# A change to a kernel

A Trainium2 kernel in raw Bass for eight cores. Each change is traced through the code before it is run; then its result is given, and at the end why.

## The inputs

The reference program's inputs, by name, type and shape, before any split over the cores:

~~~text
L0_attn_x: float32 [8, 2048, 2048]
L0_attn_Wq: float32 [2048, 2048]
L0_attn_Wk: float32 [2048, 2048]
L0_attn_Wv: float32 [2048, 2048]
L0_attn_Wg: float32 [2048, 16]
L0_attn_bg: float32 [16]
L0_attn_Wo: float32 [2048, 2048]
L0_attn_bo: float32 [2048]
L0_ffn_wq_gate: int32 [5632, 2048]
L0_ffn_s_gate: float32 [5632]
L0_ffn_wq_up: int32 [5632, 2048]
L0_ffn_s_up: float32 [5632]
L0_ffn_wq_down: int32 [2048, 5632]
L0_ffn_s_down: float32 [2048]
~~~

## The kernel

This version passes the check below. Parts that the changes do not touch are left out, as marked.

~~~python
import contextlib
import numpy as np
import concourse.bass as bass
import concourse.mybir as mybir
from concourse.bass_utils import run_bass_kernel_spmd
F32 = mybir.dt.float32
BF16 = mybir.dt.bfloat16
I32 = mybir.dt.int32
F16 = mybir.dt.float16
AF = mybir.ActivationFunctionType
ALU = mybir.AluOpType
E_LO = float(np.float64(0.0005) / 0.9995)
# ... lines 13 to 15 left out
L, DM, FH, H = 2048, 2048, 5632, 16
NC = L // 128
KT = DM // 128
HG, NG = 4, 4
SEQ = [(g, b * 4 + i) for b in range(4) for g in (0, 1) for i in range(4)]
SEQ += [(g, c) for g in (2, 3) for c in range(NC)]
NU = len(SEQ)
# ... lines 23 to 39 stand in the diff
        return nc.dram_tensor(name, shape, dt, kind=kind).ap()
    x_h = ext("x", [L, DM], F32)
    xT_h = ext("xT", [DM, L], F32)
    w_h = {p: ext("w" + p, [NG, 128, KT * 512], F32) for p in "qkv"}
    wg_h = ext("wg", [128, KT * H], F32)
# ... lines 45 to 51 stand in the diff
    sd_h = ext("sd", [128, DT], F32)
    rope_h = ext("rope", [L, 128], F32)
# ... lines 54 to 60 stand in the diff
    t1k, t2k, t1q, t2q = [at(n, 128, 512, F32, BASE + 81920 + i * 2048) for i, n in
                          enumerate(("t1k", "t2k", "t1q", "t2q"))]
    xnT = at("xnT", 128, KT * L, F16, R1)
    xb = [at("xb0", 128, DM, F32, YT + 8192), at("xb1", 128, DM, F32, W_SLOT[5])]
    xnb = at("xnb", 128, DM, F16, BASE + 90112)
    ys = [at(f"ys{i}", 128, HG * 512, BF16, YT + i * 4096) for i in range(4)]
    yto = [at(f"yto{i}", 128, HG * L, BF16, W_SLOT[i]) for i in range(3)]
    cur = [WB]
    def work(name, parts, cols, dt, nbytes):
        t = at(name, parts, cols, dt, cur[0])
        cur[0] += (nbytes + 15) // 16 * 16
        assert cur[0] <= 229344, name
        return t
# ... lines 74 to 87 left out
    rope = [work(f"rope{i}", 128, 128, F32, 512) for i in range(2)]
    lnp = [work(f"lnp{i}", 128, 4, F32, 16) for i in range(2)]
    dens = work("dens", 128, HG, F32, 16)
    rden = work("rden", 128, HG, F32, 16)
    bg_sb = work("bg_sb", H, 1, F32, 4)
    nbg = work("nbg", H, 1, F32, 4)
# ... lines 94 to 99 stand in the diff
    bscr = at("bscr", 16, 128, F32, cur[0])
    sg_sb = work("sg_sb", 128, FKT, F32, FKT * 4)
    su_sb = work("su_sb", 128, FKT, F32, FKT * 4)
    sd_sb = work("sd_sb", 128, DT, F32, DT * 4)
    bo_sb = work("bo_sb", 128, DT, F32, DT * 4)
# ... lines 105 to 119 stand in the diff
        return cnt(u, (NC - 1,))
    def n_smul(u):
        return cnt(u, (0, NC - 1))
    def before(u):
        kept = [i for i in range(u) if SEQ[i][0] % 2 == SEQ[u][0] % 2 and SEQ[i][1] < NC - 1]
# ... lines 125 to 135 left out
    with contextlib.ExitStack() as st:
        def sem(name):
            return st.enter_context(nc.semaphore(name))
        def sems(name, n):
            return [sem(f"{name}{i}") for i in range(n)]
        pb = [st.enter_context(nc.psum_tensor(f"pb{i}", [128, 512], F32)) for i in range(8)]
        pbh = [p[:].bitcast(BF16) for p in pb]
        pbx = [p[:].bitcast(F16) for p in pb]
        iota_done, eps_ve, const_ve, nbg_ve = sem("iota_done"), sem("eps_ve"), sem("const_ve"), sem("nbg_ve")
        small_in, bg_in, wg_in = sem("small_in"), sem("bg_in"), sem("wg_in")
        x_in, rope_in = sems("x_in", 2), sems("rope_in", 2)
        w_in = [sems(f"w_in{i}h", 2) for i in range(6)]
        ln_ve, std_act, xn_act, xt_mm, xnT_act = sem("ln_ve"), sem("std_act"), sem("xn_act"), sem("xt_mm"), sem("xnT_act")
        logit_mm, adec_mm, dec_ve, dec_exp = sem("logit_mm"), sem("adec_mm"), sem("dec_ve"), sem("dec_exp")
        k_mm, q_mm, v_mm = sem("k_mm"), sem("q_mm"), sem("v_mm")
        k_rot, q_rot = sem("k_rot"), sem("q_rot")
        k_add, q_add = sem("k_add"), sem("q_add")
        k_elu, q_elu = sem("k_elu"), sem("q_elu")
        k_fin, q_fin, v_fin = sem("k_fin"), sem("q_fin"), sem("v_fin")
        qkT_mm, qkT_act = sem("qkT_mm"), sem("qkT_act")
        score_mm, masked = sem("score_mm"), sem("masked")
        numer_mm, state_mm = sem("numer_mm"), sem("state_mm")
        den_ve, y_ve, s_add, s_mul, sb_act = sem("den_ve"), sem("y_ve"), sem("s_add"), sem("s_mul"), sem("sb_act")
# ... lines 159 to 171 stand in the diff
            return t[:].rearrange("p (h x j) -> p h x j", h=HG, x=2)
        def yT_cols(k, tb):
            g, a = k // HG, k % HG * 512
            if g == NG - 1:
                return ys[tb][:, a:a + 512]
            return yto[g][:, tb * 2048 + a:tb * 2048 + a + 512]
# ... lines 178 to 186 stand in the diff
                def weights(slot, p, g):
                    for hf in range(2):
                        c0 = hf * 8 * 512
                        e.dma_start(wsl[slot][:, c0:c0 + 4096], w_h[p][g, :, c0:c0 + 4096]
                                    ).then_inc(w_in[slot][hf], 16)
# ... lines 192 to 198 left out
                for w in range(NU + 2):
# ... lines 200 to 203 left out
                    if u >= 0 and SEQ[u][1] not in (0, NC - 1):
# ... lines 205 to 208 left out
                        e.tensor_tensor(s3, s3, aC[:, a0:a0 + HG][:, :, None].broadcast_to([128, HG, 129]),
                                        ALU.mult).then_inc(s_mul, 1)
                    if w < NU:
                        e.wait_ge(k_rot, w + 1)
                        e.tensor_tensor(t1k[:], t1k[:], t2k[:], ALU.add).then_inc(k_add, 1)
                        e.wait_ge(q_rot, w + 1)
                        e.tensor_tensor(t1q[:], t1q[:], t2q[:], ALU.add).then_inc(q_add, 1)
# ... lines 216 to 219 left out
                    if w in (27, 31):
# ... lines 221 to 225 left out
                        e.wait_ge(v_mm, w + 1)
                        weights(o + 2, "v", 2 + o // 3)
                    if w == 50:
                        e.wait_ge(xt_mm, 2 * NC)
                        e.dma_start(wob[0][:], wo_h[0, :, :]).then_inc(wo_in[0], 16)
                    if w == NU:
                        e.wait_ge(k_mm, NU)
# ... lines 233 to 252 stand in the diff
                    if t in (2, 3):
                        e.wait_ge(xn_act, t - 1)
                    elif t >= 4:
# ... lines 256 to 272 left out
                for w in range(NU + 2):
# ... lines 274 to 279 left out
                    if u >= 0 and SEQ[u][0] < NG - 1 and SEQ[u][1] % 4 == 3:
                        g, c = SEQ[u]
                        b, _ = block(u)
                        e.wait_ge(yT_act, u + 1)
                        e.dma_start(yt_sp[g, c // 4, :, :], ys[b][:]).then_inc(yt_out[b], 16)
                    if w == 40:
# ... lines 286 to 291 stand in the diff
                        for g in range(NG - 1):
                            e.wait_ge((k_mm, q_mm, v_mm)[g], 3 * NC)
                            e.dma_start(yto[g][:].rearrange("p (b f) -> p b f", b=4),
                                        yt_sp[g, :, :, :].rearrange("b p f -> p b f")).then_inc(yt_in[g], 16)
# ... lines 296 to 339 stand in the diff
                    slot = g % 2 * 3 + i
                    if u:
                        e.wait_ge((k_rot, q_rot, v_fin)[i], u)
                    for k in range(KT):
                        if c == 0 and k % 8 == 0:
                            e.wait_ge(w_in[slot][k // 8], 16 * (g // 2 + 1))
                        mm = e.matmul(pb[i][:], xcols(k, c), wsl[slot][:, k * 512:(k + 1) * 512],
                                      start=(k == 0), stop=(k == KT - 1))
                    mm.then_inc((k_mm, q_mm, v_mm)[i], 1)
                def logits(t, w):
# ... lines 350 to 353 left out
                    e.wait_ge(xnT_act, 2 * (t + 1))
                    for k in range(KT):
                        mm = e.matmul(pb[4][0:H, 0:128], wgb[:, k * H:(k + 1) * H], xcols(k, t),
                                      start=(k == 0), stop=(k == KT - 1))
                    mm.then_inc(logit_mm, 1)
                def decays(t, w):
                    if w >= 2:
                        e.wait_ge(yT_act, w - 1)
# ... lines 362 to 365 left out
                def transpose_x(t, w):
# ... lines 367 to 369 left out
                    if t:
                        e.wait_ge(xnT_act, 2 * t)
# ... lines 372 to 374 left out
                    for hf in range(2):
                        for k in range(8 * hf, 8 * hf + 8):
                            mm = e.transpose(pbx[6 - hf][:, (k % 8) * 128:(k % 8 + 1) * 128],
                                             xnb[:, k * 128:(k + 1) * 128], identx[:])
                        mm.then_inc(xt_mm, 1)
                def transpose_qk(u):
# ... lines 381 to 387 left out
                    for h in range(HG):
                        mm = e.transpose(pbh[3][:, h * 128:(h + 1) * 128], qb[:, h * 128:(h + 1) * 128], ident[:])
                    mm.then_inc(qkT_mm, 1)
                def transpose_y(u):
                    e.wait_ge(y_ve, u + 1)
                    for h in range(HG):
                        mm = e.transpose(pbh[7][:, h * 128:(h + 1) * 128], yb[:, h * 128:(h + 1) * 128], ident[:])
                    mm.then_inc(yT_mm, 1)
                def scores(u, gates):
# ... lines 397 to 401 left out
                    for h in range(HG):
                        mm = e.matmul(pb[4][:, h * 128:(h + 1) * 128],
                                      qkT[:, 512 + h * 128:512 + (h + 1) * 128],
                                      qkT[:, h * 128:(h + 1) * 128], start=True, stop=True)
                    mm.then_inc(score_mm, 1)
                def recur(u, w):
# ... lines 408 to 410 left out
                    if u:
                        e.wait_ge(yT_act, u)
                        e.wait_ge(y_ve, u)
                    for t in at_step(w):
                        e.wait_ge(xnT_act, 2 * (t + 1))
# ... lines 416 to 425 left out
                    for h in range(HG):
# ... lines 427 to 435 left out
                        mm = e.matmul(pb[5][:, h * 128:(h + 1) * 128], a, vb[u % 2][:, h * 128:(h + 1) * 128],
                                      start=(c == 0), stop=True)
                    mm.then_inc(numer_mm, 1)
                    if c == NC - 1:
                        return
                    for h in range(HG):
                        mm = e.matmul(pb[6][:, h * 128:(h + 1) * 128], kb[u % 2][:, h * 128:(h + 1) * 128],
                                      vb[u % 2][:, h * 128:(h + 1) * 128], start=True, stop=True)
                    mm.then_inc(state_mm, 1)
                def out_proj(dt, tb, k0, k1):
                    if k0 == 0:
# ... lines 447 to 452 left out
                        if dt >= 2:
                            e.wait_ge(wo_act, dt * 4 + tb - 7)
                        if dt == 0:
                            if tb == 0:
                                e.wait_ge(k_rot, NU)
                            if tb == 1:
                                e.wait_ge(q_rot, NU)
                            if tb == 3:
                                e.wait_ge(v_fin, NU)
                    for k in range(k0, k1):
                        mm = e.matmul(wo_bank(dt, tb)[:], wob[dt % 4][:, k * 128:(k + 1) * 128], yT_cols(k, tb),
                                      start=(k == 0), stop=(k == KT - 1))
                    if k1 == KT:
                        mm.then_inc(wo_mm, 1)
                for w in range(-1, NU + 2):
                    if 0 <= w < NU:
                        if SEQ[w][0] == 0:
                            e.wait_ge(xnT_act, 2 * (SEQ[w][1] + 1))
# ... lines 471 to 494 left out
                    if w == NU:
                        out_proj(0, 3, 0, 12)
                e.wait_ge(yT_act, NU)
                for tb in range(4):
                    out_proj(0, tb, 12, KT)
# ... lines 500 to 544 stand in the diff
                    b, n = x_buf(t)
                    e.wait_ge(x_in[b], 16 * n)
                    for i in range(4):
# ... lines 548 to 553 left out
                def scale_shift(t):
# ... lines 555 to 560 left out
                    e.tensor_scalar(out=p[:, 1:2], in0=mv[:, 0:1], scalar1=-1.0, scalar2=p[:, 0:1],
                                    op0=ALU.mult, op1=ALU.mult).then_inc(ln_ve, 1)
# ... lines 563 to 572 left out
                def decay_out(t):
                    cs = slice(t * H, (t + 1) * H)
                    e.wait_ge(adec_mm, t + 1)
                    e.tensor_copy(ainv[:, cs], pb[7][:, 400:416]).then_inc(dec_ve, 1)
                    e.tensor_copy(ainv_b[:, cs], pb[7][:, 400:416]).then_inc(dec_ve, 1)
                    e.reciprocal(aC[:, cs], pb[7][:, 416:432]).then_inc(dec_ve, 1)
                def rotate(u, b, t1, t2, rot, mm, fin):
# ... lines 580 to 582 left out
                    e.wait_ge(mm, u + 1)
# ... lines 584 to 590 left out
                    e.tensor_tensor(halves(t2)[:, :, 1, :], p4[:, :, 0, :],
                                    sn[:, None, :].broadcast_to([128, HG, 64]), ALU.mult).then_inc(rot, 1)
                def final_k(u):
# ... lines 594 to 597 left out
                    e.scalar_tensor_tensor(out=kb[u % 2][:], in0=t2k[:], scalar=1.0, in1=t1k[:],
                                           op0=ALU.min, op1=ALU.add).then_inc(k_fin, 1)
                def final_q(u):
# ... lines 601 to 603 left out
                    e.scalar_tensor_tensor(out=qb[:], in0=t2q[:], scalar=1.0, in1=t1q[:],
                                           op0=ALU.min, op1=ALU.add).then_inc(q_fin, 1)
                def final_v(u):
                    g, c = SEQ[u]
                    a0 = c * H + g * HG
                    e.wait_ge(v_mm, u + 1)
# ... lines 610 to 616 left out
                def mask_scores(u):
# ... lines 618 to 621 left out
                    e.tensor_tensor(heads(Am), heads(pb[4]), mask[:, None, :].broadcast_to([128, HG, 128]),
                                    ALU.mult).then_inc(masked, 1)
                def outputs(u):
# ... lines 625 to 627 left out
                    e.scalar_tensor_tensor(out=dens[:], in0=ainv[:, a0:a0 + HG], scalar=ATT_EPS,
                                           in1=pb[7][:, 256:260], op0=ALU.mult, op1=ALU.add).then_inc(den_ve, 1)
# ... lines 630 to 643 left out
                    e.tensor_tensor(heads(yb), heads(pb[5]), rden[:, :, None].broadcast_to([128, HG, 128]),
                                    ALU.mult).then_inc(y_ve, 1)
# ... lines 646 to 648 left out
                    if c == 0:
                        e.tensor_tensor(s3[:, :, 0:128], heads(pb[6]), ac.broadcast_to([128, HG, 128]), ALU.mult
                                        ).then_inc(s_add, 1)
                    else:
# ... lines 653 to 658 stand in the diff
                e.tensor_scalar(out=ident16[:], in0=t1k[0:16, 0:16], scalar1=0.0, scalar2=None, op0=ALU.is_equal)
                e.tensor_scalar(out=mask[:], in0=t1k[:, 0:128], scalar1=-0.5, scalar2=None, op0=ALU.is_gt
                                ).then_inc(const_ve, 1)
# ... lines 662 to 665 left out
                for w in range(-2, NU + 2):
# ... lines 667 to 680 left out
                    if 0 <= w < NU:
                        final_k(w)
                    for t in at_step(w + 1):
                        stats(t)
# ... lines 685 to 734 stand in the diff
                    g, c = SEQ[u]
                    if c:
                        e.wait_ge(s_mul, n_smul(u))
# ... lines 738 to 740 left out
                    e.activation(S_b[g % 2][:], S_f[g % 2][:], AF.Copy).then_inc(sb_act, 1)
                def qk_out(u):
# ... lines 743 to 745 left out
                    e.activation(qkT[:], pbh[3], AF.Copy).then_inc(qkT_act, 1)
                def y_out_(u):
# ... lines 748 to 752 left out
                    e.activation(ys[b][:].rearrange("p (h t) -> p h t", h=HG)[:, :, c % 4 * 128:(c % 4 + 1) * 128],
                                 pbh[7][:, 0:512].rearrange("p (h t) -> p h t", h=HG), AF.Copy
                                 ).then_inc(yT_act, 1)
                def deviation(t):
                    if t == 0:
                        e.wait_ge(eps_ve, 1)
                    e.wait_ge(ln_ve, 7 * t + 5)
                    e.activation(lnp[t % 2][:, 2:3], mv[:, 1:2], AF.Sqrt, bias=lneps[:]).then_inc(std_act, 1)
                def normalise(t):
# ... lines 762 to 764 left out
                    e.activation(xnb[:], xb[x_buf(t)[0]][:], AF.Identity, bias=lnp[t % 2][:, 1:2],
                                 scale=lnp[t % 2][:, 0:1]).then_inc(xn_act, 1)
# ... lines 767 to 795 left out
                e.wait_ge(small_in, 64)
                for dt in range(DT):
                    for tb in range(4):
                        e.wait_ge(wo_mm, dt * 4 + tb + 1)
                        if dt >= 2 and tb == 0:
# ... lines 801 to 819 stand in the diff
    t = np.arange(n, dtype=np.float32)
    freqs = (t[:, None] * inv[None, :]).astype(np.float32)
    cos = np.cos(freqs.astype(np.float64)).astype(np.float32)
    sin = np.sin(freqs.astype(np.float64)).astype(np.float32)
    return np.concatenate([cos, sin], axis=1)
def make_in_maps(x_full, wq, wk, wv, wg, bg, wo, bo, wqg, sg, wqu, su, wqd, sd):
    def f32(a):
        return np.ascontiguousarray(np.asarray(a, np.float32))
    def proj(w):
        return f32(np.asarray(w, np.float32).reshape(KT, 128, NG, 512).transpose(2, 1, 0, 3)
                   ).reshape(NG, 128, KT * 512)
    def stationary(w, nb, kb):
# ... lines 832 to 845 stand in the diff
    return [dict(base, x=f32(x_full[b]), xT=f32(x_full[b].T)) for b in range(x_full.shape[0])]
def kernel(L0_attn_x, L0_attn_Wq, L0_attn_Wk, L0_attn_Wv, L0_attn_Wg, L0_attn_bg,
           L0_attn_Wo, L0_attn_bo, L0_ffn_wq_gate, L0_ffn_s_gate, L0_ffn_wq_up,
           L0_ffn_s_up, L0_ffn_wq_down, L0_ffn_s_down):
    x = np.asarray(L0_attn_x, dtype=np.float32)
# ... lines 851 to 856 left out
~~~

## The check

Each version is built for the chip and then run in the instruction-level simulator with its race detector on. The run must end, and the outputs must be finite and agree with the reference within bounds. A version can fail by a data race, a semaphore race, a deadlock, NaN or inf, wrong values, a read of memory that it has not written, or a refusal by the build. The simulator fills memory that was never written with NaN and refuses most reads of bytes that still belong to an earlier tile.

## Change 1, to the kernel above

~~~diff
--- before.py
+++ after.py
@@ -23,17 +23,21 @@
 T_STEP = [t - 1 if t < 4 else 2 * t - 4 for t in range(NC)]
 DEC = 6
 FKT = FH // 128
-NSP = 21
+NB = FKT
+LH = L // 2
 DT = DM // 128
 BASE = 16512
 R1 = BASE + 94208
 R2 = BASE + 159744
-R3 = BASE + 180224
-R4 = BASE + 202752
+R4 = BASE + 204800
 R5 = BASE + 210944
 WB = BASE + 192512
 W_SLOT = [BASE + i * 16384 for i in range(5)] + [R2]
 YT = BASE + 176128
+RAW = [R2, R2 + 8192, BASE + 184320]
+SUMS = [BASE + 192512, BASE + 198656]
+GSET = [BASE + 151552, BASE + 176128]
+ORDER = (1, 2, 6, 7, 5, 4, 3)
 def build_program():
     nc = bass.Bass("TRN2", target_bir_lowering=False)
     def ext(name, shape, dt, kind="ExternalInput"):
@@ -45,7 +49,7 @@
     bg_h = ext("bg", [H, 1], F32)
     wo_h = ext("wo", [DT, 128, KT * 128], F32)
     bo_h = ext("bo", [128, DT], F32)
-    wgu_h = ext("wgu", [FKT, 128, 2 * KT * 128], I32)
+    wgu_h = ext("wgu", [NB, 128, 4096], I32)
     sg_h = ext("sg", [128, FKT], F32)
     su_h = ext("su", [128, FKT], F32)
     wd_h = ext("wd", [DT, 128, FKT * 128], I32)
@@ -54,7 +58,7 @@
     yT_h = ext("yT", [DM, L], F32, "ExternalOutput")
     yt_sp = ext("yt_sp", [NG - 1, 4, 128, HG * 512], BF16, "Internal")
     s_sp = ext("s_sp", [DT, 128, L], F32, "Internal")
-    gu_sp = ext("gu_sp", [NSP, 128, L], BF16, "Internal")
+    xn_sp = ext("xn_sp", [128, KT * LH], F16, "Internal")
     def at(name, parts, cols, dt, offset):
         return nc.alloc_sbuf_tensor_at(name, [parts, cols], dt, offset=offset, align_bytes=16)
     wsl = [at(f"wsl{i}", 128, KT * 512, BF16, o) for i, o in enumerate(W_SLOT)]
@@ -94,6 +98,7 @@
     bnst = work("bnst", 128, 24, F32, 96)
     mv = work("mv", 128, 2, F32, 8)
     lneps = work("lneps", 128, 1, F32, 4)
+    nzero = work("nzero", 128, 1, F32, 4)
     ident16 = work("ident16", 16, 16, F32, 64)
     wgb = work("wgb", 128, KT * H, BF16, KT * H * 2)
     cur[0] = max(cur[0], R5)
@@ -105,15 +110,16 @@
     wob = [at(f"wob{i}", 128, KT * 128, BF16, o) for i, o in
            enumerate([BASE + 90112] + [W_SLOT[3] + i * 4096 for i in range(3)])]
     sst = [at(f"sst{i}", 128, L, F32, W_SLOT[4] + i * 8192) for i in range(2)]
-    wgu = [at(f"wgu{i}", 128, 2 * KT * 128, F16, R2 + i * 8192) for i in range(2)]
-    stag = at("stag", 128, L, BF16, R2 + 16384)
-    gub = at("gub", 128, (FKT - NSP) * L, BF16, BASE)
-    gul = at("gul", 128, NSP * L, BF16, R1)
-    wdb = [at(f"wdb{i}", 128, FKT * 128, BF16, R3 + i * 11264) for i in range(2)]
-    gs = [at(f"gs{i}", 128, 512, F32, R4 + i * 2048) for i in range(2)]
-    ein_s = at("ein_s", 128, 512, F32, R4)
-    ein_x = at("ein_x", 128, 512, F32, R4 + 2048)
-    eg = [at(f"eg{i}", 128, 512, F32, R4 + 4096 + i * 2048) for i in range(2)]
+    xr = xnT[:, 0:KT * LH]
+    xt = at("xt", 128, 3 * 4096, F16, R1 + 32768)
+    raw = [at(f"raw{i}", 128, 4096, F16, o) for i, o in enumerate(RAW)]
+    wsum = [at(f"wsum{i}", 128, 3072, F16, o) for i, o in enumerate(SUMS)]
+    gset = [[at(f"gset{i}{j}", 128, 512, F32, o + j * 2048) for j in range(4)] for i, o in enumerate(GSET)]
+    gu = at("gu", 128, FKT * LH, BF16, BASE)
+    wdb = [at("wdb0", 128, FKT * 128, BF16, RAW[2]), at("wdb1", 128, FKT * 128, BF16, RAW[0])]
+    ein_s = [at(f"ein_s{i}", 128, 512, F32, GSET[0] + i * 2048) for i in range(2)]
+    ein_x = [at(f"ein_x{i}", 128, 512, F32, GSET[0] + 4096 + i * 2048) for i in range(2)]
+    eg = [at(f"eg{i}", 128, 512, F32, GSET[1] + i * 2048) for i in range(4)]
     def cnt(u, skip):
         return sum(1 for g, c in SEQ[:u + 1] if c not in skip)
     def n_state(u):
@@ -159,13 +165,17 @@
         yT_mm, yT_act = sem("yT_mm"), sem("yT_act")
         yt_out, yt_in = sems("yt_out", 2), sems("yt_in", 3)
         wo_in, wo_mm, wo_act, s_out = sems("wo_in", 4), sem("wo_mm"), sem("wo_act"), sems("s_out", 2)
-        gu_w, gu_sub = sems("gu_w", 2), sem("gu_sub")
-        gate_mm, up_mm, gate_act, gu_ve = sem("gate_mm"), sem("up_mm"), sem("gate_act"), sem("gu_ve")
-        spill = sems("spill", 4)
-        gu_in = sems("gu_in", 7)
-        wd_in, wd_sub = sems("wd_in", 2), sem("wd_sub")
+        xn_out, xr_in, xt_ve = sem("xn_out"), sem("xr_in"), sem("xt_ve")
+        raw_in, zero_act, prep_ve = sems("raw_in", 3), sem("zero_act"), sem("prep_ve")
+        p1_mm, p2_mm, p3_mm, p4_mm = sem("p1_mm"), sem("p2_mm"), sem("p3_mm"), sem("p4_mm")
+        p5_mm, p6_mm, p7_mm = sem("p5_mm"), sem("p6_mm"), sem("p7_mm")
+        e1_act, e2_ve, e3_ve, c5_ve = sem("e1_act"), sem("e2_ve"), sem("e3_ve"), sem("c5_ve")
+        c11_ve, c12_ve, c21_ve = sem("c11_ve"), sem("c12_ve"), sem("c21_ve")
+        silu11, silu12, silu21, silu22 = sem("silu11"), sem("silu12"), sem("silu21"), sem("silu22")
+        gu11, gu12, gu21, gu22 = sem("gu11"), sem("gu12"), sem("gu21"), sem("gu22")
+        wd_in, wd_sub = [sems(f"wd_in{i}h", 2) for i in range(2)], sem("wd_sub")
         down_mm, silu_act, mul_ve, add_ve = sem("down_mm"), sem("silu_act"), sem("mul_ve"), sem("add_ve")
-        es_in, ex_in, y_out = sem("es_in"), sem("ex_in"), sems("y_out", 2)
+        es_in, ex_in, y_out = sems("es_in", 2), sems("ex_in", 2), sems("y_out", 4)
         def heads(t):
             return t[:].rearrange("p (h j) -> p h j", h=HG)
         def halves(t):
@@ -178,9 +188,18 @@
         WO_BANK = [0, 1, 6, 2, 3, 4, 5, 7]
         def wo_bank(dt, tb):
             return pb[WO_BANK[(dt * 4 + tb) % 8]]
-        def hidden(k, tb):
-            t, i = (gul, k) if k < NSP else (gub, k - NSP)
-            return t[:, i * L + tb * 512:i * L + (tb + 1) * 512]
+        WO_LAST = [WO_BANK.index(b) for b in range(8)]
+        def slot_of(m, p):
+            return m // NB * (7 * NB + 2 * DT) + m % NB * 7 + ORDER.index(p)
+        def prod(m, p):
+            return pb[slot_of(m, p) % 8]
+        def e_slot(n):
+            return (n // (2 * DT) + 1) * 7 * NB + n
+        def etiles(m):
+            return gset[m % 2]
+        def gu_tile(m, i, j):
+            a = (m % NB // 2 * 2 + i) * LH + j * 512
+            return gu[:, a:a + 512]
         with nc.Block() as blk:
             @blk.gpsimd
             def _(e):
@@ -233,20 +252,36 @@
                         for dt in range(1, 4):
                             e.dma_start(wob[dt][:], wo_h[dt, :, :]).then_inc(wo_in[dt], 16)
                         e.wait_ge(v_mm, NU)
-                        for ht in range(2):
-                            e.dma_start(wgu[ht][:], wgu_h[ht, :, :]).then_inc(gu_w[ht], 16)
+                        for m in range(2):
+                            e.dma_start(raw[m][:], wgu_h[m, :, :]).then_inc(raw_in[m], 16)
                 for dt in range(4, DT):
                     e.wait_ge(wo_mm, 4 * (dt - 3))
                     e.dma_start(wob[dt % 4][:], wo_h[dt, :, :]).then_inc(wo_in[dt % 4], 16)
-                e.wait_ge(wo_mm, 4 * DT)
-                for dt in range(2):
-                    e.dma_start(wdb[dt][:], wd_h[dt, :, :]).then_inc(wd_in[dt], 16)
-                for ht in range(2, FKT):
-                    e.wait_ge(up_mm, 4 * (ht - 1))
-                    e.dma_start(wgu[ht % 2][:], wgu_h[ht, :, :]).then_inc(gu_w[ht % 2], 16)
-                for dt in range(2, DT):
-                    e.wait_ge(down_mm, 4 * (dt - 1))
-                    e.dma_start(wdb[dt % 2][:], wd_h[dt, :, :]).then_inc(wd_in[dt % 2], 16)
+                for tp in range(2):
+                    for m in range(tp * NB, (tp + 1) * NB):
+                        if m < 2:
+                            continue
+                        if m == 2:
+                            e.wait_ge(wo_mm, 4 * DT)
+                        elif m == NB:
+                            e.wait_ge(down_mm, 2 * DT - 2)
+                        elif m in (NB + 1, NB + 2):
+                            e.wait_ge(down_mm, 2 * DT)
+                        else:
+                            e.wait_ge(p3_mm, m - 2)
+                        e.dma_start(raw[m % 3][:], wgu_h[m % NB, :, :]).then_inc(raw_in[m % 3], 16)
+                    for dt in range(DT):
+                        d = tp * DT + dt
+                        for hf in range(2):
+                            if dt == 0:
+                                e.wait_ge(p3_mm, ((NB - 2, NB - 1), (2 * NB - 1, 2 * NB - 1))[tp][hf])
+                            elif dt == 1:
+                                e.wait_ge(p3_mm, (tp + 1) * NB)
+                            else:
+                                e.wait_ge(down_mm, 2 * (d - 1))
+                            a = hf * 22 * 128
+                            e.dma_start(wdb[dt % 2][:, a:a + 2816], wd_h[dt, :, a:a + 2816]
+                                        ).then_inc(wd_in[dt % 2][hf], 16)
             @blk.sync
             def _(e):
                 def x_load(t):
@@ -286,6 +321,9 @@
                         e.wait_ge(adec_mm, NC)
                         for t, h in ((sg_sb, sg_h), (su_sb, su_h), (sd_sb, sd_h), (bo_sb, bo_h)):
                             e.dma_start(t[:], h).then_inc(small_in, 16)
+                    if w == 44:
+                        e.wait_ge(xnT_act, 2 * NC)
+                        e.dma_start(xn_sp, xnT[:, KT * LH:2 * KT * LH]).then_inc(xn_out, 16)
                     if w == 54:
                         for b in range(2):
                             e.wait_ge(yt_out[b], 16 * 6)
@@ -296,44 +334,36 @@
                 for dt in range(DT):
                     e.wait_ge(wo_act, 4 * (dt + 1))
                     e.dma_start(s_sp[dt, :, :], sst[dt % 2][:]).then_inc(s_out[dt % 2], 16)
-                for j in range(4 * NSP):
-                    tb = j % 4
-                    e.wait_ge(gu_ve, j + 1)
-                    e.dma_start(gu_sp[j // 4, :, tb * 512:(tb + 1) * 512], stag[:, tb * 512:(tb + 1) * 512]
-                                ).then_inc(spill[tb], 16)
-                for tb in range(4):
-                    e.wait_ge(spill[tb], 16 * NSP)
-                e.wait_ge(up_mm, 4 * FKT)
-                for i in range(7):
-                    e.dma_start(gul[:].rearrange("p (k f) -> p k f", f=L)[:, 3 * i:3 * i + 3, :],
-                                gu_sp.rearrange("k p f -> p k f")[:, 3 * i:3 * i + 3, :]
-                                ).then_inc(gu_in[i], 16)
                 for i in range(2):
                     e.wait_ge(s_out[i], 16 * DT // 2)
-                e.wait_ge(gu_ve, 4 * FKT)
-                for n in range(4 * DT):
-                    dt, tb = n // 4, n % 4
-                    if n:
-                        e.wait_ge(mul_ve, n)
-                    e.dma_start(ein_s[:], s_sp[dt, :, tb * 512:(tb + 1) * 512]).then_inc(es_in, 16)
-                    if n:
-                        e.wait_ge(add_ve, n)
-                    e.dma_start(ein_x[:], xT_h[dt * 128:(dt + 1) * 128, tb * 512:(tb + 1) * 512]
-                                ).then_inc(ex_in, 16)
-                    if n:
-                        m = n - 1
-                        e.dma_start(yT_h[m // 4 * 128:(m // 4 + 1) * 128, m % 4 * 512:(m % 4 + 1) * 512],
-                                    eg[m % 2][:]).then_inc(y_out[m % 2], 16)
-                m = 4 * DT - 1
-                e.wait_ge(add_ve, m + 1)
-                e.dma_start(yT_h[m // 4 * 128:(m // 4 + 1) * 128, m % 4 * 512:(m % 4 + 1) * 512],
-                            eg[m % 2][:]).then_inc(y_out[m % 2], 16)
-                for i in range(2):
-                    e.wait_ge(y_out[i], 16 * 2 * DT)
+                for tp in range(2):
+                    if tp == 0:
+                        e.wait_ge(xn_out, 16)
+                        e.wait_ge(p3_mm, NB)
+                        e.dma_start(xr, xn_sp).then_inc(xr_in, 16)
+                    for done in (gu11, gu12, gu21, gu22):
+                        e.wait_ge(done, (tp + 1) * NB // 2)
+                    for i in range(2 * DT + 1):
+                        n = tp * 2 * DT + i
+                        dt, c0 = i // 2, tp * LH + i % 2 * 512
+                        if i < 2 * DT:
+                            if n >= 2:
+                                e.wait_ge(add_ve, n - 1)
+                            e.dma_start(ein_s[n % 2][:], s_sp[dt, :, c0:c0 + 512]).then_inc(es_in[n % 2], 16)
+                            e.dma_start(ein_x[n % 2][:], xT_h[dt * 128:(dt + 1) * 128, c0:c0 + 512]
+                                        ).then_inc(ex_in[n % 2], 16)
+                        if i:
+                            dt, c0 = (i - 1) // 2, tp * LH + (i - 1) % 2 * 512
+                            e.wait_ge(add_ve, n)
+                            e.dma_start(yT_h[dt * 128:(dt + 1) * 128, c0:c0 + 512], eg[(n - 1) % 4][:]
+                                        ).then_inc(y_out[(n - 1) % 4], 16)
+                for i in range(4):
+                    e.wait_ge(y_out[i], 16 * DT)
             @blk.tensor
             def _(e):
                 def xcols(k, t):
-                    return xnT[:, k * L + t * 128:k * L + (t + 1) * 128]
+                    a = (t // 8 * KT + k) * LH + t % 8 * 128
+                    return xnT[:, a:a + 128]
                 def project(u, p):
                     g, c = SEQ[u]
                     i = "kqv".index(p)
@@ -500,45 +530,54 @@
                 for dt in range(1, DT):
                     for tb in range(4):
                         out_proj(dt, tb, 0, KT)
-                for j in range(4 * FKT):
-                    ht, tb = j // 4, j % 4
-                    if tb == 0:
-                        e.wait_ge(gu_sub, ht + 1)
-                    for w, done in ((0, gate_mm), (1, up_mm)):
-                        b = (2 * j + w) % 8
-                        if j >= 4:
-                            e.wait_ge((gate_act, gu_ve)[w], j - 3)
-                        elif j == 0 and w == 0:
-                            e.wait_ge(wo_act, 4 * DT)
-                        for k in range(KT):
-                            a = (w * KT + k) * 128
-                            mm = e.matmul(pb[b][:], wgu[ht % 2][:, a:a + 128],
-                                          xnT[:, k * L + tb * 512:k * L + (tb + 1) * 512],
-                                          start=(k == 0), stop=(k == KT - 1))
-                        mm.then_inc(done, 1)
-                e.wait_ge(wd_sub, 2)
-                for k in range(NSP, FKT):
-                    for b in range(8):
-                        if k == NSP:
-                            e.wait_ge(gu_ve, 4 * FKT - 3 + b // 2)
-                        e.matmul(pb[b][:], wdb[b // 4][:, k * 128:(k + 1) * 128], hidden(k, b % 4),
-                                 start=(k == NSP), stop=False)
-                for n in range(8):
-                    for k in range(NSP):
-                        if n == 0 and k % 3 == 0:
-                            e.wait_ge(gu_in[k // 3], 16)
-                        mm = e.matmul(pb[n][:], wdb[n // 4][:, k * 128:(k + 1) * 128], hidden(k, n % 4),
-                                      start=False, stop=(k == NSP - 1))
-                    mm.then_inc(down_mm, 1)
-                for n in range(8, 4 * DT):
-                    dt = n // 4
-                    if n % 4 == 0:
-                        e.wait_ge(wd_sub, dt + 1)
-                    e.wait_ge(silu_act, n - 7)
-                    for k in range(FKT):
-                        mm = e.matmul(pb[n % 8][:], wdb[dt % 2][:, k * 128:(k + 1) * 128], hidden(k, n % 4),
-                                      start=(k == 0), stop=(k == FKT - 1))
-                    mm.then_inc(down_mm, 1)
+                def bank_free(n):
+                    if n < 8:
+                        e.wait_ge(wo_act, 4 * DT - 7 + WO_LAST[n])
+                        return
+                    tp, q = divmod(n - 8, 7 * NB + 2 * DT)
+                    if q >= 7 * NB:
+                        e.wait_ge(silu_act, tp * 2 * DT + q - 7 * NB + 1)
+                        return
+                    m, p = tp * NB + q // 7, ORDER[q % 7]
+                    done, times = {1: (e1_act, 1), 2: (c11_ve, 1), 6: (e2_ve, 1), 7: (e3_ve, 1),
+                                   5: (c5_ve, 2), 4: (c21_ve, 1), 3: (c12_ve, 1)}[p]
+                    e.wait_ge(done, times * (m + 1))
+                def product(m, p, wt, a, x, b, step):
+                    bank_free(slot_of(m, p))
+                    for k in range(8):
+                        mm = e.matmul(prod(m, p)[:], wt[:, a + k * 128:a + (k + 1) * 128],
+                                      x[:, b + k * step:b + k * step + 512],
+                                      start=(k == 0), stop=(k == 7))
+                    return mm
+                for tp in range(2):
+                    for m in range(tp * NB, (tp + 1) * NB):
+                        r, z = raw[m % 3], wsum[m % 2]
+                        e.wait_ge(zero_act, m + 1)
+                        if m % NB == 0:
+                            e.wait_ge(xt_ve, 4 * (tp + 1))
+                        product(m, 1, r, 0, xr, 0, LH).then_inc(p1_mm, 1)
+                        product(m, 2, r, 1024, xr, 8 * LH, LH).then_inc(p2_mm, 1)
+                        e.wait_ge(prep_ve, 4 * m + 2)
+                        product(m, 6, z, 0, xt, 4096, 512).then_inc(p6_mm, 1)
+                        e.wait_ge(prep_ve, 4 * m + 3)
+                        product(m, 7, z, 1024, xr, 512, LH).then_inc(p7_mm, 1)
+                        product(m, 5, r, 2048, xt, 0, 512).then_inc(p5_mm, 1)
+                        product(m, 4, r, 3072, xt, 8192, 512).then_inc(p4_mm, 1)
+                        e.wait_ge(prep_ve, 4 * m + 4)
+                        product(m, 3, z, 2048, xr, 8 * LH + 512, LH).then_inc(p3_mm, 1)
+                    for i in range(2 * DT):
+                        n = tp * 2 * DT + i
+                        dt = i // 2
+                        bank_free(e_slot(n))
+                        for k in range(FKT):
+                            if i % 2 == 0 and k % 22 == 0:
+                                e.wait_ge(wd_sub, 2 * (tp * DT + dt) + k // 22 + 1)
+                            if i == 0 and k in (0, FKT - 2):
+                                e.wait_ge(gu12, (tp + 1) * NB // 2 - (k == 0))
+                            a = k * LH + i % 2 * 512
+                            mm = e.matmul(pb[e_slot(n) % 8][:], wdb[dt % 2][:, k * 128:(k + 1) * 128],
+                                          gu[:, a:a + 512], start=(k == 0), stop=(k == FKT - 1))
+                        mm.then_inc(down_mm, 1)
             @blk.vector
             def _(e):
                 def stats(t):
@@ -653,6 +692,7 @@
                         e.tensor_tensor(s3[:, :, 0:128], s3[:, :, 0:128], heads(pb[6]), ALU.add
                                         ).then_inc(s_add, 1)
                 e.memset(lneps[:], LN_EPS).then_inc(eps_ve, 1)
+                e.memset(nzero[:], -128.0).then_inc(eps_ve, 1)
                 e.wait_ge(iota_done, 1)
                 e.tensor_scalar(out=ident[:], in0=t1k[:, 0:128], scalar1=0.0, scalar2=None, op0=ALU.is_equal)
                 e.tensor_scalar(out=identx[:], in0=t1k[:, 0:128], scalar1=0.0, scalar2=None, op0=ALU.is_equal)
@@ -685,50 +725,125 @@
                     if 0 <= w < NU:
                         final_v(w)
                         final_q(w)
-                def sub_gu(ht):
-                    e.wait_ge(gu_w[ht % 2], 16 * (ht // 2 + 1))
-                    e.tensor_scalar(out=wgu[ht % 2][:], in0=wgu[ht % 2][:], scalar1=128.0, scalar2=None,
-                                    op0=ALU.subtract).then_inc(gu_sub, 1)
-                def sub_wd(dt):
-                    e.wait_ge(wd_in[dt % 2], 16 * (dt // 2 + 1))
-                    e.tensor_scalar(out=wdb[dt % 2][:], in0=wdb[dt % 2][:], scalar1=128.0, scalar2=None,
-                                    op0=ALU.subtract).then_inc(wd_sub, 1)
-                sub_gu(0)
-                sub_gu(1)
-                sub_wd(0)
-                sub_wd(1)
-                for j in range(4 * FKT):
-                    ht, tb = j // 4, j % 4
-                    if ht < NSP:
-                        o = stag[:, tb * 512:(tb + 1) * 512]
-                        if ht:
-                            e.wait_ge(spill[tb], 16 * ht)
-                    else:
-                        a = (ht - NSP) * L + tb * 512
-                        o = gub[:, a:a + 512]
-                    e.wait_ge(up_mm, j + 1)
-                    e.wait_ge(gate_act, j + 1)
-                    e.scalar_tensor_tensor(out=o, in0=pb[(2 * j + 1) % 8][:], scalar=su_sb[:, ht:ht + 1],
-                                           in1=gs[j % 2][:], op0=ALU.mult, op1=ALU.mult).then_inc(gu_ve, 1)
-                    if tb == 1 and 1 <= ht < FKT - 1:
-                        sub_gu(ht + 1)
-                for n in range(4 * DT):
-                    dt = n // 4
-                    if n % 4 == 1 and 1 <= dt < DT - 1:
-                        sub_wd(dt + 1)
-                    e.wait_ge(silu_act, n + 1)
-                    e.wait_ge(es_in, 16 * (n + 1))
-                    e.tensor_tensor(eg[n % 2][:], eg[n % 2][:], ein_s[:], ALU.mult).then_inc(mul_ve, 1)
-                    e.wait_ge(ex_in, 16 * (n + 1))
-                    e.wait_ge(mul_ve, n + 1)
-                    e.tensor_tensor(eg[n % 2][:], eg[n % 2][:], ein_x[:], ALU.add).then_inc(add_ve, 1)
+                def x_sums(tp):
+                    def q(i, j):
+                        return xr.rearrange("p (k t) -> p k t", t=LH)[:, 8 * i:8 * i + 8, 512 * j:512 * j + 512]
+                    t1, t2, t4 = [xt[:, i * 4096:(i + 1) * 4096].rearrange("p (k t) -> p k t", t=512)
+                                  for i in range(3)]
+                    e.tensor_tensor(t1, q(0, 1), q(0, 0), ALU.subtract).then_inc(xt_ve, 1)
+                    e.wait_ge(xt_ve, 4 * tp + 1)
+                    e.tensor_tensor(t2, q(1, 1), t1, ALU.subtract).then_inc(xt_ve, 1)
+                    e.tensor_tensor(q(0, 1), q(1, 1), q(0, 1), ALU.subtract).then_inc(xt_ve, 1)
+                    e.wait_ge(xt_ve, 4 * tp + 2)
+                    e.tensor_tensor(t4, q(1, 0), t2, ALU.subtract).then_inc(xt_ve, 1)
+                def sum1(m):
+                    r = raw[m % 3]
+                    e.wait_ge(zero_act, m + 1)
+                    e.tensor_tensor(r[:, 2048:3072], r[:, 2048:3072], r[:, 3072:4096], ALU.add
+                                    ).then_inc(prep_ve, 1)
+                def sum2(m):
+                    r, z = raw[m % 3], wsum[m % 2]
+                    e.wait_ge(prep_ve, 4 * m + 1)
+                    if m >= 2:
+                        e.wait_ge(p6_mm, m - 1)
+                    e.tensor_tensor(z[:, 0:1024], r[:, 2048:3072], r[:, 0:1024], ALU.subtract
+                                    ).then_inc(prep_ve, 1)
+                def sum3(m):
+                    r, z = raw[m % 3], wsum[m % 2]
+                    e.wait_ge(prep_ve, 4 * m + 2)
+                    if m >= 2:
+                        e.wait_ge(p7_mm, m - 1)
+                    e.tensor_tensor(z[:, 1024:2048], r[:, 3072:4096], z[:, 0:1024], ALU.subtract
+                                    ).then_inc(prep_ve, 1)
+                def sum4(m):
+                    r, z = raw[m % 3], wsum[m % 2]
+                    e.wait_ge(prep_ve, 4 * m + 2)
+                    if m >= 2:
+                        e.wait_ge(p3_mm, m - 1)
+                    e.tensor_tensor(z[:, 2048:3072], r[:, 1024:2048], z[:, 0:1024], ALU.subtract
+                                    ).then_inc(prep_ve, 1)
+                def prepare(m):
+                    sum1(m)
+                    sum2(m)
+                    sum3(m)
+                    sum4(m)
+                def result(m, p, mm, old, i, new, signal, used):
+                    if m % 2 == 0 and m >= 2:
+                        e.wait_ge(used, m // 2)
+                    e.wait_ge(mm, m + 1)
+                    e.wait_ge(*old)
+                    e.tensor_tensor(etiles(m)[new][:], prod(m, p)[:], etiles(m)[i][:], ALU.add
+                                    ).then_inc(signal, 1)
+                def gate_times_up(m, i, j, t, done, gate, signal):
+                    if m % 2:
+                        h = m % NB // 2 * 2 + i
+                        e.wait_ge(*done)
+                        e.wait_ge(gate, m // 2 + 1)
+                        e.scalar_tensor_tensor(out=gu_tile(m, i, j), in0=etiles(m)[t][:], scalar=su_sb[:, h:h + 1],
+                                               in1=etiles(m - 1)[t][:], op0=ALU.mult, op1=ALU.mult
+                                               ).then_inc(signal, 1)
+                def sub_wd(d):
+                    for hf in range(2):
+                        w = wdb[d % 2][:, hf * 2816:(hf + 1) * 2816]
+                        e.wait_ge(wd_in[d % 2][hf], 16 * (d // 2 + 1))
+                        e.tensor_scalar(out=w, in0=w, scalar1=128.0, scalar2=None, op0=ALU.subtract
+                                        ).then_inc(wd_sub, 1)
+                e.wait_ge(v_mm, NU)
+                e.wait_ge(xn_out, 16)
+                x_sums(0)
+                e.wait_ge(yT_act, NU)
+                prepare(0)
+                e.wait_ge(small_in, 64)
+                for tp in range(2):
+                    for i in range(NB):
+                        m = tp * NB + i
+                        if m == 1:
+                            for b in range(2):
+                                e.wait_ge(s_out[b], 16 * DT // 2)
+                        result(m, 6, p6_mm, (e1_act, m + 1), 0, 1, e2_ve, gu12)
+                        e.wait_ge(e2_ve, m + 1)
+                        result(m, 2, p2_mm, (e1_act, m + 1), 0, 0, c11_ve, gu11)
+                        result(m, 7, p7_mm, (e2_ve, m + 1), 1, 2, e3_ve, gu21)
+                        gate_times_up(m, 0, 0, 0, (c11_ve, m + 1), silu11, gu11)
+                        if i < NB - 1:
+                            sum1(m + 1)
+                        result(m, 5, p5_mm, (e3_ve, m + 1), 2, 3, c5_ve, gu22)
+                        if i < NB - 1:
+                            sum2(m + 1)
+                        result(m, 5, p5_mm, (e2_ve, m + 1), 1, 1, c5_ve, gu12)
+                        if i < NB - 1:
+                            sum3(m + 1)
+                        gate_times_up(m, 1, 1, 3, (c5_ve, 2 * m + 1), silu22, gu22)
+                        result(m, 4, p4_mm, (e3_ve, m + 1), 2, 2, c21_ve, gu21)
+                        if i < NB - 1:
+                            sum4(m + 1)
+                        gate_times_up(m, 1, 0, 2, (c21_ve, m + 1), silu21, gu21)
+                        result(m, 3, p3_mm, (c5_ve, 2 * m + 2), 1, 1, c12_ve, gu12)
+                        gate_times_up(m, 0, 1, 1, (c12_ve, m + 1), silu12, gu12)
+                    sub_wd(tp * DT)
+                    for i in range(2 * DT):
+                        n = tp * 2 * DT + i
+                        t = eg[n % 4]
+                        e.wait_ge(silu_act, n + 1)
+                        e.wait_ge(es_in[n % 2], 16 * (n // 2 + 1))
+                        e.tensor_tensor(t[:], t[:], ein_s[n % 2][:], ALU.mult).then_inc(mul_ve, 1)
+                        e.wait_ge(ex_in[n % 2], 16 * (n // 2 + 1))
+                        e.wait_ge(mul_ve, n + 1)
+                        e.tensor_tensor(t[:], t[:], ein_x[n % 2][:], ALU.add).then_inc(add_ve, 1)
+                        if i % 2 == 0 and i // 2 < DT - 1:
+                            sub_wd(tp * DT + i // 2 + 1)
+                        if tp == 0 and i == 6:
+                            e.wait_ge(xr_in, 16)
+                            x_sums(1)
+                        if tp == 0 and i == 2 * DT - 2:
+                            prepare(NB)
             @blk.scalar
             def _(e):
                 def x_out(t):
                     for hf in range(2):
                         e.wait_ge(xt_mm, 2 * t + hf + 1)
-                        x3 = xnT[:].rearrange("p (k l) -> p k l", k=KT)
-                        e.activation(x3[:, 8 * hf:8 * hf + 8, t * 128:(t + 1) * 128],
+                        x3 = xnT[:].rearrange("p (b k l) -> p b k l", b=2, k=KT)[:, t // 8, :, :]
+                        e.activation(x3[:, 8 * hf:8 * hf + 8, t % 8 * 128:(t % 8 + 1) * 128],
                                      pbx[6 - hf].rearrange("p (k l) -> p k l", k=8), AF.Copy
                                      ).then_inc(xnT_act, 1)
                 def state_out(u):
@@ -801,19 +916,53 @@
                             e.wait_ge(s_out[dt % 2], 16 * (dt // 2))
                         e.activation(sst[dt % 2][:, tb * 512:(tb + 1) * 512], wo_bank(dt, tb)[:], AF.Identity,
                                      bias=bo_sb[:, dt:dt + 1]).then_inc(wo_act, 1)
-                for j in range(4 * FKT):
-                    ht = j // 4
-                    e.wait_ge(gate_mm, j + 1)
-                    if j >= 2:
-                        e.wait_ge(gu_ve, j - 1)
-                    e.activation(gs[j % 2][:], pb[(2 * j) % 8][:], AF.Silu, scale=sg_sb[:, ht:ht + 1]
-                                 ).then_inc(gate_act, 1)
-                for n in range(4 * DT):
-                    e.wait_ge(down_mm, n + 1)
-                    if n >= 2:
-                        e.wait_ge(y_out[n % 2], 16 * (n // 2))
-                    e.activation(eg[n % 2][:], pb[n % 8][:], AF.Silu, scale=sd_sb[:, n // 4:n // 4 + 1]
-                                 ).then_inc(silu_act, 1)
+                def zero_point(m):
+                    e.wait_ge(raw_in[m % 3], 16 * (m // 3 + 1))
+                    e.activation(raw[m % 3][:], raw[m % 3][:], AF.Identity, bias=nzero[:]).then_inc(zero_act, 1)
+                def keep(m):
+                    if m >= 2:
+                        e.wait_ge(gu11, m // 2)
+                    e.wait_ge(p1_mm, m + 1)
+                    e.activation(etiles(m)[0][:], prod(m, 1)[:], AF.Copy).then_inc(e1_act, 1)
+                def gate(m, i, t, done, signal):
+                    h = m % NB // 2 * 2 + i
+                    e.wait_ge(*done)
+                    e.activation(etiles(m)[t][:], etiles(m)[t][:], AF.Silu, scale=sg_sb[:, h:h + 1]
+                                 ).then_inc(signal, 1)
+                for tp in range(2):
+                    if tp == 0:
+                        e.wait_ge(eps_ve, 2)
+                        zero_point(0)
+                    for i in range(NB):
+                        m = tp * NB + i
+                        if tp == 1 and i == 0:
+                            e.wait_ge(add_ve, 2 * DT)
+                        if i == 1:
+                            if tp == 0:
+                                e.wait_ge(wo_mm, 4 * DT)
+                            else:
+                                for b in range(4):
+                                    e.wait_ge(y_out[b], 16 * DT // 2)
+                        keep(m)
+                        if i % 2:
+                            gate(m - 1, 1, 2, (c21_ve, m), silu21)
+                            gate(m - 1, 0, 1, (c12_ve, m), silu12)
+                        if i < NB - 1:
+                            zero_point(m + 1)
+                        if i % 2 == 0:
+                            gate(m, 0, 0, (c11_ve, m + 1), silu11)
+                            gate(m, 1, 3, (c5_ve, 2 * m + 1), silu22)
+                    for done in (gu11, gu12, gu21, gu22):
+                        e.wait_ge(done, (tp + 1) * NB // 2)
+                    for i in range(2 * DT):
+                        n = tp * 2 * DT + i
+                        if tp == 0 and i == 2 * DT - 2:
+                            zero_point(NB)
+                        e.wait_ge(down_mm, n + 1)
+                        if n >= 4:
+                            e.wait_ge(y_out[n % 4], 16 * (n // 4))
+                        e.activation(eg[n % 4][:], pb[e_slot(n) % 8][:], AF.Silu, scale=sd_sb[:, i // 2:i // 2 + 1]
+                                     ).then_inc(silu_act, 1)
     return nc
 def make_rope_tables(n):
     inv = (1.0 / (10000.0 ** (np.arange(64, dtype=np.float64) / 64.0))).astype(np.float32)
@@ -832,14 +981,16 @@
         return np.asarray(w).reshape(nb, 128, kb, 128).transpose(0, 3, 2, 1)
     def columns(a):
         return f32(np.asarray(a, np.float32).reshape(-1, 128).T)
-    gu = np.stack([stationary(np.asarray(w, np.int32), FKT, KT) for w in (wqg, wqu)], axis=2)
+    def quarters(w):
+        return np.asarray(w, np.int32).reshape(NB // 2, 2, 128, 2, 8, 128).transpose(0, 5, 1, 3, 4, 2)
+    gu = np.stack([quarters(w) for w in (wqg, wqu)], axis=1)
     base = dict(
         wq=proj(wq), wk=proj(wk), wv=proj(wv),
         wg=f32(np.asarray(wg, np.float32).reshape(KT, 128, H).transpose(1, 0, 2)).reshape(128, KT * H),
         bg=f32(np.asarray(bg).reshape(H, 1)),
         wo=f32(stationary(np.asarray(wo, np.float32).T, DT, KT)).reshape(DT, 128, KT * 128),
         bo=columns(bo), sg=columns(sg), su=columns(su), sd=columns(sd),
-        wgu=np.ascontiguousarray(gu, np.int32).reshape(FKT, 128, 2 * KT * 128),
+        wgu=np.ascontiguousarray(gu, np.int32).reshape(NB, 128, 4096),
         wd=np.ascontiguousarray(stationary(np.asarray(wqd, np.int32), DT, FKT)).reshape(DT, 128, FKT * 128),
         rope=make_rope_tables(L),
     )
~~~

### Trace

1. Hunks in order.
- Constants: NSP and R3 go, R4 moves; RAW, SUMS, GSET and ORDER arrive.
- DRAM: wgu_h is rewritten with the same shape, [44,128,4096], gu_sp goes, xn_sp arrives.
- SBUF: nzero, xr, xt, raw, wsum, gset, gu, new wdb, ein and eg.
- Semaphores: p1..p7, e/c, silu, gu, prep, xt and others.
- Bank helpers: slot_of, prod, e_slot, WO_LAST.
- gpsimd, sync: new raw, wd, xn, ein and y loops.
- PE: xcols by token half, seven products, then down.
- DVE: nzero memset, x_sums, sum1..4, result, gate_times_up, sub_wd.
- ACT: x_out layout, zero_point, keep, gate.
- Host: quarters.

2. SBUF map, relative to BASE. gu is 44·1024·2 = 90112, so 0..90112. xr is 94208..126976, xt 126976..151552, gset0 151552..159744, raw0/raw1 159744..176128, gset1 176128..184320, raw2 184320..192512, wsum0 192512..198656, wsum1 to 204800. wdb0 (11264) is 184320..195584, over raw2 and part of wsum0. wdb1 is 159744..171008, over raw0 and part of raw1. Each overlap needs an order.

3. Is nzero, read until the end, under wsum? It follows rope, dens, bnst and lneps in the work area, which begins at 192512. wsum takes the first 12288 bytes. Lines 74–87 are left out, but the names used (S_f and S_b for two sets, two kb and vb, qb, yb, qkT, Am, ainv, aC) come to more than 12288 if they stand there. Nothing printed places nzero below 204800. Its growth is 16 bytes; that `cur[0] = max(cur[0], R5)` "likely absorbs it" is only a guess, since it rests on the left-out lines.

4. Does the algebra hold? With weight quarters A11, A12, A21, A22 at 0, 1024, 2048, 3072: sum1 = A21+A22 = S1; sum2 = S1−A11 = S2; sum3 = A22−S2 = A11−A21 = S3; sum4 = A12−S2 = S4. For x: t1 = B12−B11, t2 = B22−t1, q(0,1) becomes B22−B12, t4 = B21−t2, the negated usual T4. Tiles: 1 = P1+P6; 0 = P1+P2 = C11; 2 = tile 1+P7; 3 = tile 2+P5 = C22; 1 += P5; 2 += P4, the sign carried by t4, = C21; 1 += P3 = C12. This is Winograd's form. Product operands match: p7 reads xr at 512, p3 at 8·LH+512, p4 xt at 8192.

5. Host order: transpose (0,5,1,3,4,2) gives [block, p, output half, k half, k, output]; stacking on axis 1 makes even m gate and odd m up. `h = m % NB // 2 * 2 + i` agrees. Integer sums stay within about 512, exact in F16; the x sums round in F16, a small error beside the BF16 hidden values.

6. x layout: x_out writes block t//8, column t%8·128; xcols reads `(t // 8 * KT + k) * LH + t % 8 * 128`. Equal. The second half goes to xn_sp at w = 44 after `wait_ge(xnT_act, 2 * NC)`. DVE overwrites it only after v_mm NU and xn_out 16; its own rotations already waited for k_mm and q_mm. keep(0) writes gset0 after p1_mm, which follows xt_ve 4, so the order carries. The reload waits p3_mm 44; x_sums(1) waits xr_in, hence also the last xt reads.

7. First writes over older tiles. gu covers yto, wob1..3 and sst: DVE at m = 1 waits both s_out totals before its first gu write. gset1 and raw2 cover ys: ACT at i = 1 and gpsimd at m = 2 wait wo_mm 64. wob0 at 90112 lies past gu. wsum0: prepare(0) follows yT_act NU, after the last attention output.

8. raw reuse: m = 3 waits p3_mm 1, and p3 is PE's last product of m = 0; its prep wait covers sum4. wd dt 0, first half (184320..189952), waits p3_mm 42: m = 41 is the last raw2 user. The second half touches wsum0: p3_mm 43 closes m = 42. In pass 1 both wait 87, closing m = 86. dt 1 waits 44 or 88. Returning, m = 44 (raw2) waits down_mm 30, after dt 14, the last wdb0 user; m = 45, 46 wait 32. prepare(44) writes wsum0 after zero_act 45, which hangs on that load.

9. Banks. Slot 0..7 waits `4 * DT - 7 + WO_LAST[n]`: bank index idx is last evacuated at count 56+idx+1, equal. Slot 340 (p1 of m = 44): 332 gives q = 332, silu_act 25; slot 332 held down n = 24, equal. Slot 308 waits slot 300, p3 of m = 42, c12_ve 43. P5 is read twice; its wait is 2(m+1). Each result has one PSUM operand.

10. Can the engines lock? ACT at m = 0: keep, zero_point(1), then the gates. DVE at m = 0 reaches sum1(1), which needs zero_act 2, already issued. ACT at m = 1: keep(1), gates waiting c21_ve 1 and c12_ve 1 from DVE's m = 0, then zero_point(2). keep(1) needs p1 of m = 1, whose slot 7 waits only wo_act. DVE at m = 1 waits silu11 1, then zero_act 3. Middle m = 20: keep waits gu11 10, from m = 19. PE's slot 140 waits c12_ve 19. Every wait points backward.

11. The pass boundary: ACT at i = 30 waits raw_in[2] 240, the fifteenth load (2..44), released by down_mm 30; PE's n = 29 needs only silu_act 22. DVE n = 30 follows silu 31, then prepares m = 44. keep(44) waits add_ve 32, after ein in gset0; keep(45) waits 8 stores on each y_out.

12. Does PE read gu safely while waiting only gu12? gu12 is the last write of each odd m; the Trainium skill says VectorE's queue is strict FIFO, with updates at completion. k = 0 waits 21, covering h 0..41; k = 42 waits 22. Correct.

13. Tile reuse: even m ≥ 2 waits the matching gu count, and these waits, made by DVE, also cover its reads of the odd tiles 1..3 at m − 1 before m + 1 rewrites them; keep waits gu11. Same-engine reads after writes of these tiles wait e2, e3, c5, c11, c21 or c12; t1 and t2 wait xt_ve, and the sums wait prep_ve.

14. Semaphores: eps_ve has two increments, both DVE, in order; the wait for 1 is met by lneps first. es_in load n waits add_ve n−1, so two loads never share a count. y_out totals 16 each, `16 * DT`. wd_in is split per slot and half. Casting DMAs issue from gpsimd, where the Trainium skill puts casts.

15. Weighing: no fault was found. The riskiest access is prepare(44) into wsum0 under the tail of wdb0, closed by `e.wait_ge(down_mm, 2 * DT - 2)`. Remaining doubt is nzero's unseen address and F16 rounding. A pass is forecast.

Verdict before the run: it passes the check (chance of passing: 84 in 100).

### Result

The version passed the check. It also gave the right result on a Trainium2 chip.

## Why change 1 passed

A near version failed with a data race:

~~~text
RaceCondition: Single-core race (core 0)
WRITE(gu_120) without proper synchronization with prior op READ(sst0_104) that updates s_out0 to 128, but this WRITE only waited on s_out0 >= 112. The prior op is SDMA packets on HWDGE queue of SP (qSPDynamicHW) engines 0,1,2,3,4,5,6,7,8,9,10,11,12,13,14,15 (#115 on engine 0).
Prior Instruction I-1099 :  SP DMACopy out=[dt.float32@s_sp_set+3670016:[[2048, 128], [1, 2048]]] in=[dt.float32@sst0_104_set:[[2048, 128], [1, 2048]]] queue=qSPDynamicHW mode=Copy oob_is_err=True cce_op=AluOpType.bypass single_packet=False ant_dge_precooked=True  update:S[s_out0]+=16
[cut]
~~~

From that version to this one:

~~~diff
--- before.py
+++ after.py
@@ -798,4 +798,7 @@
                     for i in range(NB):
                         m = tp * NB + i
+                        if m == 1:
+                            for b in range(2):
+                                e.wait_ge(s_out[b], 16 * DT // 2)
                         result(m, 6, p6_mm, (e1_act, m + 1), 0, 1, e2_ve, gu12)
                         e.wait_ge(e2_ve, m + 1)
~~~

The easiest place to break is the reuse of the staging tiles. `sst` starts at `W_SLOT[4]`, BASE+65536, and `gu` covers BASE to BASE+90112, so hidden rows 32 to 39 lie over both `sst` tiles. SP's stores to `s_sp` read those tiles.

The last even store is dt = 14: the message's offset 3670016 is 14·128·2048, and it raises `s_out0` to 128. Without the added lines, DVE knows of `s_out0` only through ACT's `e.wait_ge(s_out[dt % 2], 16 * (dt // 2))`, which at dt = 14 gives 112, carried to DVE through `e1_act`, and through `wo_act` and PE's products. That is the message's pair: needed 128, waited 112. SP's own wait for the totals guards SP's later loads; DVE's `gu` writes of the first pass, rows 32 to 39 (m = 33 to 39) among them, wait on nothing that follows it.

The added lines at m = 1 make DVE wait `16 * DT // 2` = 128 on both semaphores. m = 1 is the first trip in which `gate_times_up` writes `gu`, and DVE's queue is in order, so all later gu writes are covered. The Trainium skill states the rule: only the full completion count shows that a DMA has finished.

The trace in hindsight. The deciding step is 7: "DVE at m = 1 waits both s_out totals before its first gu write", which is the line the near version lacked. The trace did not single it out; step 15 ranked the wsum0 reuse as riskiest, and that too holds: `down_mm` 30 covers dt 0 to 14, the last `wdb0` user. The recounts of slots 140, 308 and 340, of `raw_in[2]` 240 and of the `y_out` totals agree with the code.

Step 3 rested on left-out lines for the address of `nzero` and on a guess ("likely absorbs it"). The pass, in the simulator and on the chip, settles that doubt and the F16 rounding doubt for the inputs run.

To carry over. When a change lays a new buffer over tiles that DMAs still read, check that the final count of every such DMA reaches the engine writing it, by its own wait or by another engine's wait carried to it; a wait that another engine made only to recycle the tile is one store short.
